# A change to a kernel

A Trainium2 kernel in raw Bass. Each change is traced through the code before it is run; then its result is given, and at the end why.

## The inputs

From the reference program:

~~~python
kernel_name = 'mk_vit_tower_d2_tok_img256_r4_5aeefe'
~~~

The reference program's inputs, by name, type and shape:

~~~text
x: float32 [128, 1, 84, 84]
L0_tok_weight: float32 [1600, 64]
L0_tok_bias: float32 [64]
L0_attn_Wq: float32 [64, 64]
L0_attn_Wk: float32 [64, 64]
L0_attn_Wv: float32 [64, 64]
L0_ffn_hl_w: float32 [4, 16, 64]
L0_ffn_hl_b: float32 [4, 16]
L0_ffn_wq: float32 [4, 4, 16, 16]
L0_ffn_wk: float32 [4, 16, 16]
L0_ffn_wv: float32 [4, 16, 16]
L0_ffn_gate_w: float32 [4, 4, 64]
L0_ffn_gate_b: float32 [4, 4]
L0_ffn_ln_g: float32 [16]
L0_ffn_ln_b: float32 [16]
L0_ffn_fc1_w: float32 [16, 16]
L0_ffn_fc1_b: float32 [16]
L0_ffn_fc2_w: float32 [16, 16]
L0_ffn_fc2_b: float32 [16]
L0_ffn_fnorm_g: float32 [16]
L0_ffn_fnorm_b: float32 [16]
L0_ffn_fgate_w: float32 [4, 64]
L1_attn_Wq: float32 [64, 64]
L1_attn_bq: float32 [64]
L1_attn_Wk: float32 [64, 64]
L1_attn_bk: float32 [64]
L1_attn_Wv: float32 [64, 64]
L1_attn_bv: float32 [64]
L1_attn_Wo: float32 [64, 64]
L1_attn_bo: float32 [64]
L1_ffn_W1: float32 [64, 256]
L1_ffn_b1: float32 [256]
L1_ffn_Wg: float32 [256, 8]
L1_ffn_bg: float32 [8]
L1_ffn_Wd: float32 [8, 256, 64]
L1_ffn_bd: float32 [8, 64]
~~~

## The kernel

This version passes the check below. Parts that the changes do not touch are left out, as marked.

~~~python
import concourse.bass as bass
from concourse import mybir
from contextlib import ExitStack
B, S, D = 128, 5, 64
PH, PW, SW = 64, 25, 12
PAIRS = (SW * (S - 1) + PW + 1) // 2
STEPS = SW // 2
NH, DH, NE = 4, 16, 4
NC = NE * NH
HID, E = 256, 8
KC = HID // 128
EPS, EPS_FFN = 1e-5, 1e-8
S0 = 3
S1 = S - S0
WARM_GATES = 42
WN = E * D + E
VW = 2 * D + NH
FW = VW + NE * NC
HALF = E // 2 * D
WA_N = E + HALF
POOL_TOKENS, ACT_TOKEN, DVE_TOKEN = (0, 2), 3, 1
XCHUNKS = [(7, 9), (9, 12), (12, 18), (18, 24), (24, 30), (30, PAIRS), (0, 4), (4, 7)]
W_LAST = 2 * 2 * D
W_AT = [W_LAST + D, 0, 2 * D] + [W_LAST + D + 2 * D * (j - 2) for j in range(3, STEPS)]
WSPLIT = W_LAST
def table(*entries):
    at, found = 0, {}
    for name, count in entries:
        found[name] = (at, count)
        at += count
    return found, at
TOKB, N_TOKB = table(("tok_b", S * D), ("ones", 128))
WA, N_WA = table(("q", D), ("k", D), ("v", D), ("centre", D))
WB, N_WB = table(("hl_t", D + 1), ("hl", D), ("centre", D), ("mean", NH), ("bd_vt", D), ("bd_g", NE * NC), ("bd_q", NE * D),
                 ("bd_k", D), ("fc1", D), ("fc2", D), ("ln_g", 1), ("ln_b", 1), ("fn_g", 1), ("fn_b", 1),
                 ("fg_block", NH * NH), ("fg_t", NH))
WC, N_WC = table(("q", D), ("k", D), ("bk", 1), ("bq", 1), ("v", D), ("bv", 1), ("o_t", D), ("bo", D),
                 ("ones", 128), ("w1", HID))
ROWS, N_ROWS = table(("gate_b", NC), ("bg", E), ("first", E), ("ln_g", D), ("ln_b", D),
                     ("fn_g", D), ("fn_b", D))
def vit_tower_kernel(nc: bass.Bass, x: bass.AP, w_tok: bass.AP, tokb: bass.AP, ident_in: bass.AP, wa: bass.AP,
# ... lines 42 to 44 left out
    ALU = mybir.AluOpType
    ACT = mybir.ActivationFunctionType
    X = mybir.AxisListType.X
    ctx = ExitStack()
    with ctx:
        def sb(name, shape, dt=fp32):
            return ctx.enter_context(nc.sbuf_tensor(name, shape, dt))
        def sem(name):
            return ctx.enter_context(nc.semaphore(name))
# ... lines 54 to 56 left out
        ident = sb("ident", [128, 128])
# ... lines 58 to 77 left out
        h = sb("h", [B, S, D])
        hb = sb("hb", [B, S, D])
        st = sb("st", [B, S, 6])
        ag = sb("ag", [B, S, 2])
        lnv = sb("lnv", [B, S])
        rstd = sb("rstd", [B, S])
        rr = sb("rr", [B, S, S])
        ab = sb("ab", [B, S])
        ab2 = sb("ab2", [B, S])
        abst = sb("abst", [B, S, S])
        xc = sb("xc", [B, S, D])
        xa = sb("xa", [B, S, D])
        aT = sb("aT", [D + 1, S, B])
        q_hi = sb("q_hi", [B, S1, D])
        v_sb = sb("v_sb", [B, S, D])
        ab_sb = sb("ab_sb", [B, S, 2])
        prod = sb("prod", [B, S, S, D])
        pvp = sb("pvp", [B, S, S, D])
        sc = sb("sc", [B, S, S])
        mx = sb("mx", [B, S])
        p = sb("p", [B, S, S])
        sm = sb("sm", [B, S])
        att = sb("att", [B, S0, D])
        sxv = sb("sxv", [B, S, VW])
        gt = sb("gt", [B, S, NE * NC])
        sxc = sb("sxc", [NH, S, D])
        resid = sb("resid", [B, S, D])
        fq_hi = sb("fq_hi", [B, S1, NE * D])
        fprod = [sb(f"fprod{s}", [B, s + 1, NE * D]) for s in range(S)]
        fs = sb("fs", [B, S, S, NC])
# ... lines 108 to 166 left out
        psum = ctx.enter_context(nc.psum_tensor("psum", [128, 8, 512], fp32))
        bank = [psum[:, i, :] for i in range(8)]
        def part(tile, tab, name, n=None):
            a, c = tab[name]
            return tile[0:n, a:a + c] if n else tile[:, a:a + c]
# ... lines 172 to 177 left out
        wc_in = sem("wc_in")
        rows_in = sem("rows_in")
        onehot_in = sem("onehot_in")
        bd_in = sem("bd_in")
        gate_rows_in = sem("gate_rows_in")
        wd_in = sem("wd_in")
        idle_ready = sem("idle_ready")
        tok_done = sem("tok_done")
        h_ready = sem("h_ready")
        h_hi_mm = sem("h_hi_mm")
        h_hi = sem("h_hi")
        var_ready = sem("var_ready")
        rstd_ready = sem("rstd_ready")
        xa_lo = sem("xa_lo")
        xa_hi = sem("xa_hi")
        turned_lo = sem("turned_lo")
        turned_hi = sem("turned_hi")
        aT_lo = sem("aT_lo")
        aT_hi = sem("aT_hi")
        prep_mm = sem("prep_mm")
        prep_cp = sem("prep_cp")
        qv_hi_mm = sem("qv_hi_mm")
        qv_lo_mm = sem("qv_lo_mm")
        prod_lo = sem("prod_lo")
        q_hi_ready = sem("q_hi_ready")
        v_ready = sem("v_ready")
        v_ab = sem("v_ab")
        sprod_hi = sem("sprod_hi")
        hb_ready = sem("hb_ready")
        p_ready = sem("p_ready")
        pvp_hi = sem("pvp_hi")
        sc_ready = sem("sc_ready")
        exp_ready = sem("exp_ready")
        sxv_mm = sem("sxv_mm")
        fq_mm = sem("fq_mm")
        sxv_act = sem("sxv_act")
        sxv_dve = sem("sxv_dve")
        fq_ready = sem("fq_ready")
        fprod_ready = sem("fprod_ready")
        pads_ready = sem("pads_ready")
# ... lines 218 to 262 left out
        def over(ap, n, at):
            shape = list(ap.shape)
            return ap.unsqueeze(at).broadcast_to(shape[:at] + [n] + shape[at:])
        LO, HI = slice(0, S0), slice(S0, S)
        def gate_products(engine, s):
            n = (s + 1) * NE
            return engine.tensor_tensor(gprod[s][:, 0:n, :].rearrange("b k (f h) -> b k f h", h=NH),
                                        gt[:, 0:s + 1, :].rearrange("b t (e f h) -> b (t e) f h", e=NE, h=NH),
                                        over(fp[:, s, 0:s + 1, :].rearrange("b t (e h) -> b (t e) h", h=NH), NE, 2),
                                        ALU.mult)
        def mixed_products(engine, t):
            return engine.tensor_tensor(mixp[:, t, t:S, :].rearrange("b s (n d) -> b s n d", n=NH),
                                        over(sxv[:, t, D:2 * D].rearrange("b (n d) -> b n d", n=NH), S - t, 1),
                                        over(pc[:, t:S, t, :], DH, 3), ALU.mult)
        @block.sync
        def _(sp):
            def load_x(m):
                a, b = XCHUNKS[m]
                sp.dma_start(x_sb[:, a:b, :], x[:, a:b, :]).then_inc(x_in[m], 16)
# ... lines 282 to 287 left out
            for m in range(3, len(XCHUNKS)):
                load_x(m)
            sp.dma_start(ident[:, :], ident_in).then_inc(ident_in_s, 16)
            sp.dma_start(wb_sb[:, :], wb).then_inc(wb_in, 16)
            sp.dma_start(wc_sb[:, :], wc).then_inc(wc_in, 16)
# ... lines 293 to 296 left out
            sp.dma_start(wd_sb[:, :, :], wd).then_inc(wd_in, 16)
            for i, (a, b) in enumerate(((0, S - 1), (S - 1, S))):
                sp.wait_ge(fin_ready, i + 1)
                sp.dma_start(out[:, a:b, :], fin[:, a:b, :]).then_inc(out_done[i], 16)
            for i in range(2):
                sp.wait_ge(out_done[i], 16)
        @block.gpsimd
        def _(pool):
            G = nc.gpsimd
            MUL = ALU.mult
            pool.dma_start(tokb_sb[:, :], tokb).then_inc(tokb_in, 16)
            def attention(k, src):
                pool.wait_ge(h_ready, 2 * k - 1)
                pool.wait_ge(q_hi_ready, k)
                for s in range(S1):
                    last = G.tensor_tensor(prod[:, S0 + s, :, :], over(q_hi[:, s, :], S, 1), src[:, :, :], MUL)
                last.then_inc(sprod_hi, 1)
                if k == 2:
                    G.tensor_tensor(hb[:, :, :], h[:, :, :], over(a1_c[:, 1:1 + D], S, 1), ALU.add).then_inc(hb_ready, 1)
                pool.wait_ge(v_ready, k)
                pool.wait_ge(p_ready, k)
                for s in range(S0, S):
                    last = G.tensor_tensor(pvp[:, s, :, :], v_sb[:, :, :], over(p[:, s, :], D, 2), MUL)
                last.then_inc(pvp_hi, 1)
            attention(1, h)
            pool.wait_ge(rows_in, 16)
            for s in range(S):
                last = G.tensor_copy(gprod[s][:, (s + 1) * NE, :], part(rows_sb, ROWS, "gate_b"))
            last.then_inc(gate_b_ready, 1)
            pool.wait_ge(sxv_act, 2)
            pool.wait_ge(sxv_dve, 1)
            for i, s in enumerate((4, 3)):
                n = s + 1
                pool.wait_ge(fq_ready, i + 1)
                G.tensor_tensor(fprod[s][:, :, :].rearrange("b t (e c) -> b t e c", e=NE),
                                over(fq_hi[:, s - S0, :].rearrange("b (e c) -> b e c", e=NE), n, 1),
                                over(sxv[:, 0:n, 0:D], NE, 2), MUL).then_inc(fprod_ready, 1)
            G.tensor_scalar(iszero[:, :, :], sxv[:, :, 0:D], 0.0, None, ALU.is_equal).then_inc(iszero_ready, 1)
            pool.wait_ge(g_ready, 1)
            pool.wait_ge(fp_ready, 1)
            gate_products(G, 4).then_inc(gprod_ready, 1)
            pool.wait_ge(pc_ready, 1)
            for t in (2, 3, 4):
                mixed_products(G, t).then_inc(mixp_pool, 1)
            pool.wait_ge(gained, 1)
            pool.wait_ge(rstd_ready, 4)
            G.tensor_tensor(xh[:, :, :], f1g[:, :, :].rearrange("b s (n d) -> b (s n) d", n=NH),
                            over(rs[:, :], DH, 2), MUL).then_inc(pool_step, 1)
            pool.wait_ge(pool_step, 1)
            G.tensor_tensor(fo[:, :, :], xh[:, :, :].rearrange("b (s n) d -> b s (n d)", n=NH),
                            over(part(rows_sb, ROWS, "fn_b"), S, 1), ALU.add).then_inc(fo_ready, 1)
            attention(2, h)
            pool.wait_ge(wsel_ready, 1)
            pool.wait_ge(y_first_in, 1)
            for half in range(2):
                if half == 1:
                    pool.wait_ge(y_second_in, 1)
                e = slice(half * E // 2, (half + 1) * E // 2)
                for i, s in enumerate(POOL_TOKENS):
# ... lines 356 to 358 left out
        def _(pe):
            def mm(o, lhsT, rhs, start=True, stop=True, **k):
                return nc.tensor.matmul(o, lhsT, rhs, start=start, stop=stop, **k)
            def keep_warm(n, spare=7):
                for _ in range(n):
                    mm(bank[spare][:, :], idle[:, :], idle[:, 0:1].broadcast_to([128, 512]))
            def turn(k, src, wait_lo, n_lo, wait_hi, n_hi, hi_first=False):
                for lo in ((False, True) if hi_first else (True, False)):
                    pe.wait_ge(*((wait_lo, n_lo) if lo else (wait_hi, n_hi)))
                    for s in range(S)[LO if lo else HI]:
                        o = bank[1][0:D, s * B:(s + 1) * B] if lo else bank[2][0:D, (s - S0) * B:(s - S0 + 1) * B]
                        last = nc.tensor.transpose(o, src[:, s, :], ident[:, :])
                    last.then_inc(turned_lo if lo else turned_hi, 1)
            def attention(k, w, extra):
                n = 2 * D + extra
                pe.wait_ge(aT_hi, [0, 1, 5][k])
                for s in range(S0, S):
                    last = mm(bank[4][:, (s - S0) * n:(s - S0 + 1) * n], aT[0:D, s, :], w[:, 0:n])
                last.then_inc(qv_hi_mm, 1)
                pe.wait_ge(aT_lo, [0, 1, 5][k])
                for s in range(S0):
                    last = mm(bank[3][:, s * n:(s + 1) * n], aT[0:D, s, :], w[:, 0:n])
                last.then_inc(qv_lo_mm, 1)
            def attended_hi(k, residual):
                hi = bank[2][:, 0:S1 * D]
                mm(hi, ident[:, :], residual[:, HI, :], stop=False)
                pe.wait_ge(pvp_hi, k)
                for t in range(S):
                    last = mm(hi, ident[:, :], pvp[:, HI, t, :], start=False, stop=(t == S - 1))
                last.then_inc(h_hi_mm, 1)
            pe.wait_ge(idle_ready, 1)
            keep_warm(7)
            h_ps = bank[0]
            centre = part(wa_sb, WA, "centre")
            pe.wait_ge(wt_in[0], 16)
            order = [q for a, b in XCHUNKS for q in range(a, b)]
            chunk = {a: m for m, (a, _) in enumerate(XCHUNKS)}
            for i, q in enumerate(order):
                m, j = divmod(q, STEPS)
                if q in chunk:
# ... lines 399 to 451 left out
            mm(bank[0][:, 193:193 + D], part(wc_sb, WC, "bv", D).broadcast_to([D, B]), part(wc_sb, WC, "o_t", D),
               stop=False)
            mm(bank[0][:, 193:193 + D], part(wc_sb, WC, "ones", 1), part(wc_sb, WC, "bo", 1), start=False)
            mm(bank[0][:, 300:300 + NH], part(wb_sb, WB, "fn_b", D).broadcast_to([D, B]),
               part(wb_sb, WB, "fg_t", D)).then_inc(prep_mm, 1)
            keep_warm(2)
            pe.wait_ge(prep_cp, 6)
            mm(bank[0][0:D, 0:D], a1_t1[:, :], centre)
            mm(bank[0][0:D, D:2 * D + 2], centre, a1_y[:, :]).then_inc(prep_mm, 1)
            keep_warm(4)
            pe.wait_ge(prep_cp, 7)
            mm(bank[0][0:D, 0:D], a1_u[:, :], centre).then_inc(prep_mm, 1)
            keep_warm(6)
            attended_hi(1, h)
            keep_warm(10)
            turn(2, xa, xa_lo, 1, xa_hi, 1)
            keep_warm(1)
            pe.wait_ge(prep_cp, 5)
            pe.wait_ge(aT_lo, 2)
            for s in range(S):
                if s == S0:
                    pe.wait_ge(aT_hi, 2)
                last = mm(bank[3 + s // 2][:, (s % 2) * FW:(s % 2 + 1) * FW], aT[:, s, :], wf[:, 0:FW])
                if s in (1, 3, 4):
                    last.then_inc(sxv_mm, 1)
            for s, o in ((4, bank[6][:, 0:NE * D]), (0, bank[0][:, 0:NE * D]), (1, bank[0][:, NE * D:2 * NE * D]),
                         (3, bank[1][:, 0:NE * D]), (2, bank[2][:, 0:NE * D])):
                if s == 0:
                    pe.wait_ge(prep_cp, 8)
                mm(o, aT[:, s, :], wf[:, FW:FW + NE * D]).then_inc(fq_mm, 1)
            for s in range(S):
                last = mm(bank[7][0:NH, s * D:(s + 1) * D], aT[:, s, 0:NH], wf[:, FW + NE * D:])
# ... lines 484 to 507 left out
            pe.wait_ge(aT_lo, 3)
            mm(bank[3][0:D, 0:S0 * B], fc1, aT[:, LO, :]).then_inc(fc1_ready, 1)
            pe.wait_ge(aT_hi, 3)
            mm(bank[4][0:D, 0:S1 * B], fc1, aT[:, HI, :]).then_inc(fc1_ready, 1)
            pe.wait_ge(f1_ready, 1)
            for rows, bk in ((LO, 5), (HI, 6)):
                mm(bank[bk][:, 0:(rows.stop - rows.start) * D], ident[:, :], f1[:, rows, :], stop=False,
                   skip_group_check=True)
            for i, (rows, bk) in enumerate(((LO, 5), (HI, 6))):
# ... lines 517 to 519 left out
                last.then_inc(fc2_ready, 1)
            keep_warm(4)
            yc_s = yc[:, :, :].rearrange("b (s n) d -> b s (n d)", n=NH)
            turn(4, yc_s, yc_ready, 1, yc_ready, 2)
            keep_warm(1)
            pe.wait_ge(aT_lo, 4)
            for s in range(S):
                if s == S0:
                    pe.wait_ge(aT_hi, 4)
                last = mm(bank[0][:, s * NC:(s + 1) * NC], aT[0:D, s, :], fgw[:, :])
            last.then_inc(fgl_mm, 1)
            keep_warm(14)
            turn(5, h, h_ready, 3, h_ready, 3, hi_first=True)
            keep_warm(2)
            attention(2, a1_w, 2)
            keep_warm(26)
            pe.wait_ge(hb_ready, 1)
            attended_hi(2, hb)
            keep_warm(2)
            pe.wait_ge(h_ready, 4)
            pe.wait_ge(h_hi, 2)
            mm(bank[7][:, 0:S * D], ident[:, :], h[:, :, :], stop=False)
            keep_warm(5, spare=0)
            turn(6, xa, xa_lo, 3, xa_hi, 3)
            keep_warm(1, spare=0)
            w1 = WC["w1"][0]
            pe.wait_ge(aT_lo, 6)
            for c in range(KC):
                mm(bank[3 + c][:, 0:S0 * B], wc_sb[:, w1 + c * 128:w1 + (c + 1) * 128], aT[:, LO, :]).then_inc(w1_ready, 1)
            pe.wait_ge(aT_hi, 6)
            for c in range(KC):
                mm(bank[5 + c][:, 0:S1 * B], wc_sb[:, w1 + c * 128:w1 + (c + 1) * 128], aT[:, HI, :]).then_inc(w1_ready, 1)
            pe.wait_ge(wd_in, 16)
            def output(o, s, a, b, start=True):
                for c in range(KC):
                    last = mm(o, gT[:, c, s, :], wd_sb[:, c, a:b], start=(start and c == 0), stop=(c == KC - 1),
                              skip_group_check=not start)
                return last
            for s in range(S):
                if s in (0, S0):
                    pe.wait_ge(gT_ready, 2 if s == 0 else 4)
                output(bank[1 + s][:, 0:WA_N], s, 0, WA_N).then_inc(y_first, 1)
            output(bank[6][:, 0:HALF], DVE_TOKEN, WA_N, WN).then_inc(y_dve, 1)
# ... lines 563 to 569 left out
            turned_w = bank[1 + POOL_TOKENS[-1]][0:S * E, WA_N:WA_N + B]
            nc.tensor.transpose(turned_w, wsel[:, :, :].rearrange("b s e -> b (s e)"), ident[:, :]).then_inc(wsel_turned, 1)
            pe.wait_ge(yprod_act, 1)
            output(bank[1 + ACT_TOKEN][:, 0:HALF], ACT_TOKEN, WA_N, WN).then_inc(y_act, 1)
            output(bank[7][:, S * D:(S + 1) * D], S - 1, WN - D, WN, start=False)
            pe.wait_ge(wselT_ready, 1)
            pe.wait_ge(bd_in, 16)
            mm(bank[7][:, 0:S * D], wselT[:, :], bd_sb[:, :], start=False).then_inc(y_last, 1)
        @block.scalar
        def _(act):
            A = nc.scalar
            steps = [0]
            def inverse_std(k, out_, tmp, var, scale, eps):
                act.wait_ge(var_ready, k)
                A.activation(tmp, var, ACT.Ln, bias=eps[:, :], scale=scale).then_inc(act_step, 1)
                steps[0] += 1
                act.wait_ge(act_step, steps[0])
                A.activation(out_, tmp, ACT.Exp, scale=-0.5).then_inc(rstd_ready, 1)
            def evacuate(lo, k, g=None, b=None):
                act.wait_ge(turned_lo if lo else turned_hi, k)
                n = S0 if lo else S1
                src = bank[1 if lo else 2][0:D, 0:n * B].rearrange("d (s b) -> d s b", b=B)
                dst = aT[0:D, LO if lo else HI, :]
                if g is None:
                    A.copy(dst, src).then_inc(aT_lo if lo else aT_hi, 1)
                else:
                    A.activation(dst, src, ACT.Identity, scale=g, bias=b).then_inc(aT_lo if lo else aT_hi, 1)
            def exponent(k, out_, in_, scale=1.0):
                act.wait_ge(sc_ready, k)
                A.activation(out_, in_, ACT.Exp, scale=scale).then_inc(exp_ready, 1)
            def attention(k, k_var, extra):
                evacuate(False, [0, 1, 5][k])
                evacuate(True, [0, 1, 5][k])
                n = 2 * D + extra
                hi = bank[4][:, 0:S1 * n].rearrange("b (s c) -> b s c", c=n)
                lo = bank[3][:, 0:S0 * n].rearrange("b (s c) -> b s c", c=n)
                act.wait_ge(qv_hi_mm, k)
                A.copy(q_hi[:, :, :], hi[:, :, 0:D]).then_inc(q_hi_ready, 1)
                if k == 1:
                    A.preload_act_table_set("natural_log_exp_and_others")
                inverse_std(k_var, rstd[:, :], lnv[:, :], ag[:, :, 1], 1.0, c_eps)
                act.wait_ge(rstd_ready, k_var)
                for s in range(S0, S):
                    A.activation(v_sb[:, s, :], hi[:, s - S0, D:2 * D], ACT.Copy, scale=rstd[:, s:s + 1])
                if extra:
                    A.copy(ab_sb[:, HI, :], hi[:, :, 2 * D:n])
                act.wait_ge(prod_lo, k)
                if extra:
                    A.copy(ab_sb[:, LO, :], lo[:, :, 2 * D:n]).then_inc(v_ab, 1)
                for s in range(S0):
                    last = A.activation(v_sb[:, s, :], lo[:, s, D:2 * D], ACT.Copy, scale=rstd[:, s:s + 1])
                last.then_inc(v_ready, 1)
            def take_hi(k):
                act.wait_ge(h_hi_mm, k)
                A.copy(h[:, HI, :], bank[2][:, 0:S1 * D].rearrange("b (s d) -> b s d", d=D)).then_inc(h_hi, 1)
            A.preload_act_table_set("gelu_and_others")
            act.wait_ge(prep_mm, 1)
            A.copy(a0_t1[:, :], bank[3][0:D, 0:D]).then_inc(prep_cp, 1)
            act.wait_ge(prep_mm, 2)
            A.copy(a0_u[:, :], bank[3][0:D, 0:D]).then_inc(prep_cp, 1)
            act.wait_ge(prep_mm, 3)
            A.copy(a0_w[:, :], bank[3][0:D, 0:2 * D]).then_inc(prep_cp, 1)
            act.wait_ge(tok_done, 1)
            A.activation(h[:, :, :], bank[0][:, 0:S * D].rearrange("b (s d) -> b s d", d=D), ACT.Gelu).then_inc(h_ready, 1)
            act.wait_ge(prep_mm, 4)
            A.copy(f_r[:, :], bank[6][0:D, 0:FW - D + NE * D]).then_inc(prep_cp, 1)
            attention(1, 1, 0)
            act.wait_ge(prep_mm, 5)
            A.copy(wf[:, D:], bank[6][0:D + 1, 0:FW + NE * D])
            A.copy(wf[:, 0:D], part(wb_sb, WB, "hl")).then_inc(prep_cp, 1)
            act.wait_ge(prep_mm, 6)
            A.copy(a1_t1[:, :], bank[0][0:D, 0:D])
            A.copy(a1_y[:, :], bank[0][0:D, D:2 * D + 2])
            A.copy(a1_c[:, :], bank[0][:, 192:193 + D])
            A.copy(fgp[:, :, :, NH], over(bank[0][:, 300:300 + NH], S, 1)).then_inc(prep_cp, 1)
            exponent(1, p[:, :, :], sc[:, :, :])
            act.wait_ge(prep_mm, 7)
            A.copy(a1_w[:, D:], bank[0][0:D, D:2 * D + 2])
            A.copy(a1_u[:, :], bank[0][0:D, 0:D]).then_inc(prep_cp, 1)
            act.wait_ge(prep_mm, 8)
            A.copy(a1_w[:, 0:D], bank[0][0:D, 0:D])
            A.activation(fgw[:, :], part(wb_sb, WB, "fg_block", D), ACT.Copy,
                         scale=part(wb_sb, WB, "fn_g", D)).then_inc(prep_cp, 1)
            take_hi(1)
            inverse_std(2, rstd[:, :], lnv[:, :], ag[:, :, 1], 1.0, c_eps)
            evacuate(True, 2)
            act.wait_ge(sxv_mm, 2)
            sxv_b4 = bank[4][:, 0:2 * FW].rearrange("b (s c) -> b s c", c=FW)
            A.copy(sxv[:, 2:4, :], sxv_b4[:, :, 0:VW]).then_inc(sxv_act, 1)
            act.wait_ge(sxv_mm, 3)
            A.copy(sxv[:, 4, :], bank[5][:, 0:VW]).then_inc(sxv_act, 1)
            act.wait_ge(fq_mm, 1)
            A.copy(fq_hi[:, 1, :], bank[6][:, 0:NE * D]).then_inc(fq_ready, 1)
            A.copy(gt[:, 2:4, :], sxv_b4[:, :, VW:FW])
            A.copy(gt[:, 4, :], bank[5][:, VW:FW])
            act.wait_ge(fq_mm, 4)
            A.copy(fq_hi[:, 0, :], bank[1][:, 0:NE * D]).then_inc(fq_ready, 1)
            act.wait_ge(sxv_dve, 1)
            A.copy(gt[:, 0:2, :], bank[3][:, 0:2 * FW].rearrange("b (s c) -> b s c", c=FW)[:, :, VW:FW]
                   ).then_inc(g_ready, 1)
            act.wait_ge(sxc_mm, 1)
            A.copy(sxc[:, :, :], bank[7][0:NH, 0:S * D].rearrange("b (s d) -> b s d", s=S)).then_inc(sxc_ready, 1)
            act.wait_ge(resid_mm, 1)
            A.copy(resid[:, :, :], bank[5][:, 0:S * D].rearrange("b (s d) -> b s d", s=S)).then_inc(resid_ready, 1)
            exponent(2, fp[:, LO, 0:S0, :], fs[:, LO, 0:S0, :], scale=float(DH) ** 0.5)
            act.wait_ge(iszero_ready, 1)
            A.activation(iszero[:, :, :], iszero[:, :, :], ACT.Copy, accum_out=pads[:, :]).then_inc(pads_ready, 1)
            exponent(3, fp[:, HI, :, :], fs[:, HI, :, :], scale=float(DH) ** 0.5)
            exponent(4, gs[:, :, :], lb[:, :, :])
# ... lines 679 to 709 left out
            exponent(7, me[:, :, :], mt[:, :, :])
            def weigh(first, src):
                for e in range(E // 2):
                    last = A.activation(yprod[:, ACT_TOKEN, first + e, :], src[:, e * D:(e + 1) * D], ACT.Copy,
                                        scale=wsel[:, ACT_TOKEN, first + e:first + e + 1])
                return last
            act.wait_ge(wsel_ready, 1)
            weigh(0, bank[1 + ACT_TOKEN][:, E:WA_N]).then_inc(yprod_act, 1)
            act.wait_ge(y_pool, 1)
            A.copy(y_sb[:, :, 1, :], bank[0][:, 0:2 * HALF].rearrange("b (s c) -> b s c", s=2)).then_inc(y_second_in, 1)
            act.wait_ge(wsel_turned, 1)
            A.copy(wselT[:, :], bank[1 + POOL_TOKENS[-1]][0:S * E, WA_N:WA_N + B]).then_inc(wselT_ready, 1)
            act.wait_ge(y_act, 1)
            weigh(E // 2, bank[1 + ACT_TOKEN][:, 0:HALF]).then_inc(yprod_act, 1)
        @block.vector
        def _(dve):
            V = nc.vector
            MUL, ADD, SUB = ALU.mult, ALU.add, ALU.subtract
            steps = [0]
            def step(ins):
                steps[0] += 1
                ins.then_inc(dve_step, 1)
                return steps[0]
            def done(n):
                dve.wait_ge(dve_step, n)
            def link(ins):
                done(step(ins))
            V.memset(idle[:, :], 0.0).then_inc(idle_ready, 1)
            V.memset(aT[D:D + 1, :, :], 1.0)
            V.memset(hT[D:D + 1, :, :], 1.0)
            V.memset(fs[:, :, :, :], -1e30)
            V.memset(ones_col[:, :], 1.0)
            V.memset(c_eps[:, :], EPS)
            link(V.memset(c_epsf[:, :], EPS_FFN))
            def statistics(k_var, k_hi=0):
                for s in range(S):
                    if k_hi and s == S0:
                        dve.wait_ge(h_hi, k_hi)
                    last = V.bn_stats(st[:, s, :], h[:, s, :])
                link(last)
                for s in range(S):
                    last = V.bn_aggr(ag[:, s, :], st[:, s, :])
                last.then_inc(var_ready, 1)
                dve.wait_ge(var_ready, k_var)
            def normalise(k_var, k_hi):
                statistics(k_var, k_hi)
                link(V.tensor_tensor(xc[:, :, :], h[:, :, :], over(ag[:, :, 0], D, 2), SUB))
                dve.wait_ge(rstd_ready, k_var)
                V.tensor_tensor(xa[:, LO, :], xc[:, LO, :], over(rstd[:, LO], D, 2), MUL).then_inc(xa_lo, 1)
                V.tensor_tensor(xa[:, HI, :], xc[:, HI, :], over(rstd[:, HI], D, 2), MUL).then_inc(xa_hi, 1)
            def evacuate(lo, k):
                dve.wait_ge(turned_lo if lo else turned_hi, k)
                n = S0 if lo else S1
                V.tensor_copy(aT[0:D, LO if lo else HI, :],
                              bank[1 if lo else 2][0:D, 0:n * B].rearrange("d (s b) -> d s b", b=B)
                              ).then_inc(aT_lo if lo else aT_hi, 1)
            def attention(k, k_var, k_exp, residual):
                statistics(k_var)
                dve.wait_ge(qv_lo_mm, k)
                n = 2 * D if k == 1 else 2 * D + 2
                V.tensor_tensor(prod[:, LO, :, :],
                                over(bank[3][:, 0:S0 * n].rearrange("b (s c) -> b s c", c=n)[:, :, 0:D], S, 2),
                                over(h[:, :, :], S0, 1), MUL).then_inc(prod_lo, 1)
                dve.wait_ge(prod_lo, k)
                n_lo = step(V.tensor_reduce(sc[:, LO, :], prod[:, LO, :, :], X, ADD))
                dve.wait_ge(rstd_ready, k_var)
                n_rr = step(V.tensor_tensor(rr[:, :, :], over(rstd[:, :], S, 2), over(rstd[:, :], S, 1), MUL))
                if k == 2:
                    dve.wait_ge(v_ab, 1)
                    n = step(V.tensor_tensor(ab[:, :], ab_sb[:, :, 0], rstd[:, :], MUL))
                    n2 = step(V.tensor_tensor(ab2[:, :], ab_sb[:, :, 1], rstd[:, :], MUL))
                    done(n)
                    link(V.tensor_scalar(ab[:, :], ab[:, :], a1_c[:, 0:1], None, ADD))
                    n_rr = step(V.tensor_tensor(abst[:, :, :], over(ab[:, :], S, 2), over(ab2[:, :], S, 1), ADD))
                dve.wait_ge(sprod_hi, k)
                link(V.tensor_reduce(sc[:, HI, :], prod[:, HI, :, :], X, ADD))
                link(V.tensor_tensor(sc[:, :, :], sc[:, :, :], rr[:, :, :], MUL))
                if k == 2:
                    link(V.tensor_tensor(sc[:, :, :], sc[:, :, :], abst[:, :, :], ADD))
                link(V.tensor_reduce(mx[:, :], sc[:, :, :], X, ALU.max))
                V.tensor_tensor(sc[:, :, :], sc[:, :, :], over(mx[:, :], S, 2), SUB).then_inc(sc_ready, 1)
                dve.wait_ge(exp_ready, k_exp)
                link(V.tensor_reduce(sm[:, :], p[:, :, :], X, ADD))
                link(V.reciprocal(sm[:, :], sm[:, :]))
                scale = float(D) ** -0.5 if k == 1 else 1.0
                V.scalar_tensor_tensor(p[:, :, :], p[:, :, :], scale, over(sm[:, :], S, 2), MUL, MUL).then_inc(p_ready, 1)
                dve.wait_ge(p_ready, k)
                dve.wait_ge(v_ready, k)
                link(V.tensor_tensor(pvp[:, LO, :, :], over(v_sb[:, :, :], S0, 1), over(p[:, LO, :], D, 3), MUL))
                link(V.tensor_reduce(att[:, :, :], pvp[:, LO, :, :].rearrange("b s t d -> b s d t"), X, ADD))
                if k == 2:
                    dve.wait_ge(hb_ready, 1)
                return V.tensor_tensor(h[:, LO, :], residual[:, LO, :], att[:, :, :], ADD)
            dve.wait_ge(h_ready, 1)
            attention(1, 1, 1, h).then_inc(h_ready, 1)
            dve.wait_ge(h_ready, 2)
            normalise(2, 1)
            evacuate(False, 2)
            dve.wait_ge(sxv_mm, 1)
            V.tensor_copy(sxv[:, 0:2, :], bank[3][:, 0:2 * FW].rearrange("b (s c) -> b s c", c=FW)[:, :, 0:VW]
                          ).then_inc(sxv_dve, 1)
            dve.wait_ge(sxv_dve, 1)
            q4 = {0: bank[0][:, 0:NE * D], 1: bank[0][:, NE * D:2 * NE * D], 2: bank[2][:, 0:NE * D]}
            order = {0: 3, 1: 3, 2: 5}
# ... lines 814 to 822 left out
            def score_sums(s):
                return V.tensor_reduce(fs[:, s, 0:s + 1, :].rearrange("b t c -> b (t c)"),
                                       fprod[s][:, :, :].rearrange("b t (c d) -> b (t c) d", d=DH), X, ADD)
            blocks = ((LO, S0), (HI, S))
            def by_key(t, g):
                return t[:, blocks[g][0], 0:blocks[g][1], :].rearrange("b s t c -> b s c t")
            def key_max(g):
                return V.tensor_reduce(fm[:, blocks[g][0], :], by_key(fs, g), X, ALU.max)
            def less_max(g):
                rows, n = blocks[g]
                V.tensor_tensor(fs[:, rows, 0:n, :], fs[:, rows, 0:n, :], over(fm[:, rows, :], n, 2), SUB
                                ).then_inc(sc_ready, 1)
            def key_sum(g):
                return V.tensor_reduce(fr[:, blocks[g][0], :], by_key(fp, g), X, ADD)
            def inverse(g):
                return V.reciprocal(fr[:, blocks[g][0], :], fr[:, blocks[g][0], :])
            def normal(g):
                rows, n = blocks[g]
                return V.tensor_tensor(fp[:, rows, 0:n, :], fp[:, rows, 0:n, :], over(fr[:, rows, :], n, 2), MUL)
            def gate_sums(s):
                return V.tensor_reduce(lg[:, s, :], gprod[s][:, :, :].rearrange("b k c -> b c k"), X, ADD)
# ... lines 844 to 893 left out
            def fix(ins):
                fixes[0] += 1
                ins.then_inc(fix_step, 1)
                dve.wait_ge(fix_step, fixes[0])
# ... lines 898 to 920 left out
            def by_gate(t):
                return t[:, :, :].rearrange("b s (e h) -> b s e h", h=NH)
# ... lines 923 to 1013 left out
            done(n_fgp)
            link(V.tensor_reduce(fg[:, :, :], fgp[:, :, :, :], X, ADD))
            link(V.tensor_reduce(fgm[:, :], fg[:, :, :], X, ALU.max))
            V.tensor_tensor(fg[:, :, :], fg[:, :, :], over(fgm[:, :], NH, 2), SUB).then_inc(sc_ready, 1)
            dve.wait_ge(exp_ready, 5)
            link(V.tensor_reduce(fgr[:, :], fge[:, :, :], X, ADD))
            link(V.reciprocal(fgr[:, :], fgr[:, :]))
            link(V.tensor_tensor(fge[:, :, :], fge[:, :, :], over(fgr[:, :], NH, 2), MUL))
            dve.wait_ge(fo_ready, 1)
            fo3 = fo[:, :, :].rearrange("b s (n d) -> b (s n) d", n=NH)
            link(V.tensor_tensor(yc[:, :, :], fo3, over(fge[:, :, :].rearrange("b s n -> b (s n)"), DH, 2), MUL))
            V.tensor_tensor(h[:, :, :], h[:, :, :], yc[:, :, :].rearrange("b (s n) d -> b s (n d)", n=NH), ADD
                            ).then_inc(h_ready, 1)
            dve.wait_ge(h_ready, 3)
            attention(2, 5, 6, hb).then_inc(h_ready, 1)
            dve.wait_ge(h_ready, 4)
            normalise(6, 2)
            evacuate(True, 6)
            dve.wait_ge(y_first, S)
            dve.wait_ge(y_first_in, 1)
            V.tensor_tensor(ml[:, :, :], psum[:, 1:1 + S, 0:E], over(part(rows_sb, ROWS, "bg"), S, 1), ADD
                            ).then_inc(ml_ready, 1)
            dve.wait_ge(ml_ready, 1)
            link(V.tensor_reduce(mlm[:, :], ml[:, :, :], X, ALU.max))
            V.tensor_tensor(mt[:, :, :], ml[:, :, :], over(mlm[:, :], E, 2), SUB).then_inc(sc_ready, 1)
            dve.wait_ge(sc_ready, 7)
# ... lines 1040 to 1051 left out
            dve.wait_ge(wsel_ready, 1)
            def weigh(s, first, n, src):
                return step(V.tensor_tensor(yprod[:, s, first:first + n, :], src.rearrange("b (e c) -> b e c", e=n),
                                            over(wsel[:, s, first:first + n], D, 2), MUL))
            def expert_sums(s):
                return step(V.tensor_reduce(ysum[:, s, :], yprod[:, s, :, :].rearrange("b e c -> b c e"), X, ADD))
# ... lines 1058 to 1079 left out
def kernel(**inputs):
# ... lines 1081 to 1096 left out
    def heads(w):
        m = np.zeros((NH, w.shape[1], NH, w.shape[2]), f)
        for n in range(NH):
            m[n, :, n, :] = w[n]
        return m.reshape(NH * w.shape[1], NH * w.shape[2])
    def same(w):
        return heads(np.broadcast_to(w, (NH, DH, DH)))
    def row(a, b):
        return np.concatenate([a, b.reshape(1, -1)], axis=0)
    def pack(tab, n, rows, **blocks):
        a = np.zeros((rows, n), f)
        for name, block in blocks.items():
            block = block if block.ndim == 2 else block.reshape(-1, 1)
            a[:block.shape[0], tab[name][0]:tab[name][0] + block.shape[1]] = block
        return a
    def all_rows(v):
        return np.broadcast_to(v.reshape(1, -1), (128, v.size))
    tokb = pack(TOKB, N_TOKB, 1, tok_b=np.tile(i["L0_tok_bias"], S)[None], ones=np.ones((1, 128), f))
    wa = pack(WA, N_WA, D, q=i["L0_attn_Wq"], k=i["L0_attn_Wk"], v=i["L0_attn_Wv"].T,
              centre=(np.eye(D) - 1.0 / D).astype(f))
    hl, hb = i["L0_ffn_hl_w"].reshape(D, D), i["L0_ffn_hl_b"].reshape(-1)
# ... lines 1118 to 1127 left out
    wb = pack(WB, N_WB, D + 1, hl_t=np.concatenate([hl, hb[:, None]], axis=1), hl=row(hl.T, hb),
# ... lines 1129 to 1132 left out
              fc1=row(same(i["L0_ffn_fc1_w"].T), np.tile(i["L0_ffn_fc1_b"], NH)),
              fc2=row(same(i["L0_ffn_fc2_w"].T), np.tile(i["L0_ffn_fc2_b"], NH)),
              ln_g=np.tile(i["L0_ffn_ln_g"], NH), ln_b=np.tile(i["L0_ffn_ln_b"], NH),
              fn_g=np.tile(i["L0_ffn_fnorm_g"], NH), fn_b=np.tile(i["L0_ffn_fnorm_b"], NH),
# ... lines 1137 to 1140 left out
    rows = pack(ROWS, N_ROWS, 128, gate_b=all_rows(i["L0_ffn_gate_b"].T), bg=all_rows(i["L1_ffn_bg"]),
                first=all_rows(np.arange(E, 0, -1, dtype=f)),
                ln_g=all_rows(np.tile(i["L0_ffn_ln_g"], NH)), ln_b=all_rows(np.tile(i["L0_ffn_ln_b"], NH)),
                fn_g=all_rows(np.tile(i["L0_ffn_fnorm_g"], NH)), fn_b=all_rows(np.tile(i["L0_ffn_fnorm_b"], NH)))
# ... lines 1145 to 1152 left out
    for name, a in (("x", x), ("w_tok", tok), ("tokb", tokb), ("ident", np.eye(128, dtype=f)), ("wa", wa), ("wb", wb),
# ... lines 1154 to 1156 left out
        args.append(nc.dram_tensor(f"in_{name}", a.shape, _mybir.dt.from_np(a.dtype), kind="ExternalInput").ap())
    args.append(nc.dram_tensor("out_0", (B, S, D), _mybir.dt.from_np(np.dtype(f)), kind="ExternalOutput").ap())
# ... lines 1159 to 1162 left out
~~~

## The check

Each version is built for the chip and then run in the instruction-level simulator with its race detector on. The run must end, and the outputs must be finite and agree with the reference within bounds. A version can fail by a data race, a semaphore race, a deadlock, NaN or inf, wrong values, a read of memory that it has not written, or a refusal by the build. The simulator fills memory that was never written with NaN and refuses most reads of bytes that still belong to an earlier tile.

## Change 1, to the kernel above

~~~diff
--- before.py
+++ after.py
@@ -12,6 +12,8 @@
 EPS, EPS_FFN = 1e-5, 1e-8
 S0 = 3
 S1 = S - S0
+SQ = S0 - 1
+KEYS = (slice(0, S0), slice(S0, S))
 WARM_GATES = 42
 WN = E * D + E
 VW = 2 * D + NH
@@ -88,7 +90,7 @@
         xc = sb("xc", [B, S, D])
         xa = sb("xa", [B, S, D])
         aT = sb("aT", [D + 1, S, B])
-        q_hi = sb("q_hi", [B, S1, D])
+        q_sb = sb("q_sb", [B, S - SQ, D])
         v_sb = sb("v_sb", [B, S, D])
         ab_sb = sb("ab_sb", [B, S, 2])
         prod = sb("prod", [B, S, S, D])
@@ -184,7 +186,9 @@
         idle_ready = sem("idle_ready")
         tok_done = sem("tok_done")
         h_ready = sem("h_ready")
+        h_lo_mm = sem("h_lo_mm")
         h_hi_mm = sem("h_hi_mm")
+        h_hi_used = sem("h_hi_used")
         h_hi = sem("h_hi")
         var_ready = sem("var_ready")
         rstd_ready = sem("rstd_ready")
@@ -197,14 +201,18 @@
         prep_mm = sem("prep_mm")
         prep_cp = sem("prep_cp")
         qv_hi_mm = sem("qv_hi_mm")
+        qv_sq_mm = sem("qv_sq_mm")
         qv_lo_mm = sem("qv_lo_mm")
         prod_lo = sem("prod_lo")
         q_hi_ready = sem("q_hi_ready")
+        q_lo_ready = sem("q_lo_ready")
         v_ready = sem("v_ready")
         v_ab = sem("v_ab")
         sprod_hi = sem("sprod_hi")
+        sprod_sq = sem("sprod_sq")
         hb_ready = sem("hb_ready")
         p_ready = sem("p_ready")
+        pvp_lo = sem("pvp_lo")
         pvp_hi = sem("pvp_hi")
         sc_ready = sem("sc_ready")
         exp_ready = sem("exp_ready")
@@ -308,16 +316,18 @@
             def attention(k, src):
                 pool.wait_ge(h_ready, 2 * k - 1)
                 pool.wait_ge(q_hi_ready, k)
-                for s in range(S1):
-                    last = G.tensor_tensor(prod[:, S0 + s, :, :], over(q_hi[:, s, :], S, 1), src[:, :, :], MUL)
+                for s in range(S0, S):
+                    last = G.tensor_tensor(prod[:, s, :, :], over(q_sb[:, s - SQ, :], S, 1), src[:, :, :], MUL)
                 last.then_inc(sprod_hi, 1)
+                pool.wait_ge(q_lo_ready, k)
+                G.tensor_tensor(prod[:, SQ, :, :], over(q_sb[:, 0, :], S, 1), src[:, :, :], MUL).then_inc(sprod_sq, 1)
                 if k == 2:
                     G.tensor_tensor(hb[:, :, :], h[:, :, :], over(a1_c[:, 1:1 + D], S, 1), ALU.add).then_inc(hb_ready, 1)
                 pool.wait_ge(v_ready, k)
                 pool.wait_ge(p_ready, k)
-                for s in range(S0, S):
-                    last = G.tensor_tensor(pvp[:, s, :, :], v_sb[:, :, :], over(p[:, s, :], D, 2), MUL)
-                last.then_inc(pvp_hi, 1)
+                for keys in KEYS:
+                    G.tensor_tensor(pvp[:, HI, keys, :], over(v_sb[:, keys, :], S1, 1), over(p[:, HI, keys], D, 3), MUL
+                                    ).then_inc(pvp_hi, 1)
             attention(1, h)
             pool.wait_ge(rows_in, 16)
             for s in range(S):
@@ -376,15 +386,22 @@
                     last = mm(bank[4][:, (s - S0) * n:(s - S0 + 1) * n], aT[0:D, s, :], w[:, 0:n])
                 last.then_inc(qv_hi_mm, 1)
                 pe.wait_ge(aT_lo, [0, 1, 5][k])
-                for s in range(S0):
+                mm(bank[5][:, 0:n], aT[0:D, SQ, :], w[:, 0:n]).then_inc(qv_sq_mm, 1)
+                for s in range(SQ):
                     last = mm(bank[3][:, s * n:(s + 1) * n], aT[0:D, s, :], w[:, 0:n])
                 last.then_inc(qv_lo_mm, 1)
-            def attended_hi(k, residual):
-                hi = bank[2][:, 0:S1 * D]
+            def attended(k, residual):
+                lo, hi = bank[1][:, 0:S0 * D], bank[2][:, 0:S1 * D]
+                mm(lo, ident[:, :], residual[:, LO, :], stop=False)
                 mm(hi, ident[:, :], residual[:, HI, :], stop=False)
-                pe.wait_ge(pvp_hi, k)
-                for t in range(S):
-                    last = mm(hi, ident[:, :], pvp[:, HI, t, :], start=False, stop=(t == S - 1))
+                pe.wait_ge(pvp_lo, k)
+                for t in range(S)[KEYS[1]]:
+                    last = mm(lo, ident[:, :], pvp[:, LO, t, :], start=False, stop=(t == S - 1))
+                last.then_inc(h_lo_mm, 1)
+                for i, keys in enumerate(KEYS):
+                    pe.wait_ge(pvp_hi, 2 * k - 1 + i)
+                    for t in range(S)[keys]:
+                        last = mm(hi, ident[:, :], pvp[:, HI, t, :], start=False, stop=(t == S - 1))
                 last.then_inc(h_hi_mm, 1)
             pe.wait_ge(idle_ready, 1)
             keep_warm(7)
@@ -461,8 +478,8 @@
             keep_warm(4)
             pe.wait_ge(prep_cp, 7)
             mm(bank[0][0:D, 0:D], a1_u[:, :], centre).then_inc(prep_mm, 1)
-            keep_warm(6)
-            attended_hi(1, h)
+            keep_warm(1)
+            attended(1, h)
             keep_warm(10)
             turn(2, xa, xa_lo, 1, xa_hi, 1)
             keep_warm(1)
@@ -532,9 +549,9 @@
             turn(5, h, h_ready, 3, h_ready, 3, hi_first=True)
             keep_warm(2)
             attention(2, a1_w, 2)
-            keep_warm(26)
+            keep_warm(22)
             pe.wait_ge(hb_ready, 1)
-            attended_hi(2, hb)
+            attended(2, hb)
             keep_warm(2)
             pe.wait_ge(h_ready, 4)
             pe.wait_ge(h_hi, 2)
@@ -602,9 +619,12 @@
                 evacuate(True, [0, 1, 5][k])
                 n = 2 * D + extra
                 hi = bank[4][:, 0:S1 * n].rearrange("b (s c) -> b s c", c=n)
-                lo = bank[3][:, 0:S0 * n].rearrange("b (s c) -> b s c", c=n)
+                token_sq = bank[5][:, 0:n]
+                lo = bank[3][:, 0:SQ * n].rearrange("b (s c) -> b s c", c=n)
                 act.wait_ge(qv_hi_mm, k)
-                A.copy(q_hi[:, :, :], hi[:, :, 0:D]).then_inc(q_hi_ready, 1)
+                A.copy(q_sb[:, S0 - SQ:, :], hi[:, :, 0:D]).then_inc(q_hi_ready, 1)
+                act.wait_ge(qv_sq_mm, k)
+                A.copy(q_sb[:, 0, :], bank[5][:, 0:D]).then_inc(q_lo_ready, 1)
                 if k == 1:
                     A.preload_act_table_set("natural_log_exp_and_others")
                 inverse_std(k_var, rstd[:, :], lnv[:, :], ag[:, :, 1], 1.0, c_eps)
@@ -613,14 +633,17 @@
                     A.activation(v_sb[:, s, :], hi[:, s - S0, D:2 * D], ACT.Copy, scale=rstd[:, s:s + 1])
                 if extra:
                     A.copy(ab_sb[:, HI, :], hi[:, :, 2 * D:n])
+                    A.copy(ab_sb[:, SQ, :], token_sq[:, 2 * D:n])
+                A.activation(v_sb[:, SQ, :], token_sq[:, D:2 * D], ACT.Copy, scale=rstd[:, SQ:SQ + 1])
                 act.wait_ge(prod_lo, k)
                 if extra:
-                    A.copy(ab_sb[:, LO, :], lo[:, :, 2 * D:n]).then_inc(v_ab, 1)
-                for s in range(S0):
+                    A.copy(ab_sb[:, 0:SQ, :], lo[:, :, 2 * D:n]).then_inc(v_ab, 1)
+                for s in range(SQ):
                     last = A.activation(v_sb[:, s, :], lo[:, s, D:2 * D], ACT.Copy, scale=rstd[:, s:s + 1])
                 last.then_inc(v_ready, 1)
             def take_hi(k):
                 act.wait_ge(h_hi_mm, k)
+                act.wait_ge(h_hi_used, k)
                 A.copy(h[:, HI, :], bank[2][:, 0:S1 * D].rearrange("b (s d) -> b s d", d=D)).then_inc(h_hi, 1)
             A.preload_act_table_set("gelu_and_others")
             act.wait_ge(prep_mm, 1)
@@ -743,16 +766,24 @@
             link(V.memset(c_epsf[:, :], EPS_FFN))
             def statistics(k_var, k_hi=0):
                 for s in range(S):
-                    if k_hi and s == S0:
-                        dve.wait_ge(h_hi, k_hi)
-                    last = V.bn_stats(st[:, s, :], h[:, s, :])
-                link(last)
+                    src = h[:, s, :]
+                    if k_hi and s >= S0:
+                        if s == S0:
+                            dve.wait_ge(h_hi_mm, k_hi)
+                        src = bank[2][:, (s - S0) * D:(s - S0 + 1) * D]
+                    last = V.bn_stats(st[:, s, :], src)
+                if k_hi:
+                    last.then_inc(h_hi_used, 1)
+                    dve.wait_ge(h_hi_used, k_hi)
+                else:
+                    link(last)
                 for s in range(S):
                     last = V.bn_aggr(ag[:, s, :], st[:, s, :])
                 last.then_inc(var_ready, 1)
                 dve.wait_ge(var_ready, k_var)
             def normalise(k_var, k_hi):
                 statistics(k_var, k_hi)
+                dve.wait_ge(h_hi, k_hi)
                 link(V.tensor_tensor(xc[:, :, :], h[:, :, :], over(ag[:, :, 0], D, 2), SUB))
                 dve.wait_ge(rstd_ready, k_var)
                 V.tensor_tensor(xa[:, LO, :], xc[:, LO, :], over(rstd[:, LO], D, 2), MUL).then_inc(xa_lo, 1)
@@ -763,15 +794,15 @@
                 V.tensor_copy(aT[0:D, LO if lo else HI, :],
                               bank[1 if lo else 2][0:D, 0:n * B].rearrange("d (s b) -> d s b", b=B)
                               ).then_inc(aT_lo if lo else aT_hi, 1)
-            def attention(k, k_var, k_exp, residual):
+            def attention(k, k_var, k_exp):
                 statistics(k_var)
                 dve.wait_ge(qv_lo_mm, k)
                 n = 2 * D if k == 1 else 2 * D + 2
-                V.tensor_tensor(prod[:, LO, :, :],
-                                over(bank[3][:, 0:S0 * n].rearrange("b (s c) -> b s c", c=n)[:, :, 0:D], S, 2),
-                                over(h[:, :, :], S0, 1), MUL).then_inc(prod_lo, 1)
+                V.tensor_tensor(prod[:, 0:SQ, :, :],
+                                over(bank[3][:, 0:SQ * n].rearrange("b (s c) -> b s c", c=n)[:, :, 0:D], S, 2),
+                                over(h[:, :, :], SQ, 1), MUL).then_inc(prod_lo, 1)
                 dve.wait_ge(prod_lo, k)
-                n_lo = step(V.tensor_reduce(sc[:, LO, :], prod[:, LO, :, :], X, ADD))
+                V.tensor_reduce(sc[:, 0:SQ, :], prod[:, 0:SQ, :, :], X, ADD)
                 dve.wait_ge(rstd_ready, k_var)
                 n_rr = step(V.tensor_tensor(rr[:, :, :], over(rstd[:, :], S, 2), over(rstd[:, :], S, 1), MUL))
                 if k == 2:
@@ -782,7 +813,9 @@
                     link(V.tensor_scalar(ab[:, :], ab[:, :], a1_c[:, 0:1], None, ADD))
                     n_rr = step(V.tensor_tensor(abst[:, :, :], over(ab[:, :], S, 2), over(ab2[:, :], S, 1), ADD))
                 dve.wait_ge(sprod_hi, k)
-                link(V.tensor_reduce(sc[:, HI, :], prod[:, HI, :, :], X, ADD))
+                V.tensor_reduce(sc[:, HI, :], prod[:, HI, :, :], X, ADD)
+                dve.wait_ge(sprod_sq, k)
+                link(V.tensor_reduce(sc[:, SQ, :], prod[:, SQ, :, :], X, ADD))
                 link(V.tensor_tensor(sc[:, :, :], sc[:, :, :], rr[:, :, :], MUL))
                 if k == 2:
                     link(V.tensor_tensor(sc[:, :, :], sc[:, :, :], abst[:, :, :], ADD))
@@ -795,13 +828,16 @@
                 V.scalar_tensor_tensor(p[:, :, :], p[:, :, :], scale, over(sm[:, :], S, 2), MUL, MUL).then_inc(p_ready, 1)
                 dve.wait_ge(p_ready, k)
                 dve.wait_ge(v_ready, k)
-                link(V.tensor_tensor(pvp[:, LO, :, :], over(v_sb[:, :, :], S0, 1), over(p[:, LO, :], D, 3), MUL))
-                link(V.tensor_reduce(att[:, :, :], pvp[:, LO, :, :].rearrange("b s t d -> b s d t"), X, ADD))
-                if k == 2:
-                    dve.wait_ge(hb_ready, 1)
-                return V.tensor_tensor(h[:, LO, :], residual[:, LO, :], att[:, :, :], ADD)
+                V.tensor_tensor(pvp[:, LO, KEYS[1], :], over(v_sb[:, KEYS[1], :], S0, 1), over(p[:, LO, KEYS[1]], D, 3),
+                                MUL).then_inc(pvp_lo, 1)
+                link(V.tensor_tensor(pvp[:, LO, KEYS[0], :], over(v_sb[:, KEYS[0], :], S0, 1),
+                                     over(p[:, LO, KEYS[0]], D, 3), MUL))
+                link(V.tensor_reduce(att[:, :, :], pvp[:, LO, KEYS[0], :].rearrange("b s t d -> b s d t"), X, ADD))
+                dve.wait_ge(h_lo_mm, k)
+                return V.tensor_tensor(h[:, LO, :], bank[1][:, 0:S0 * D].rearrange("b (s d) -> b s d", d=D),
+                                       att[:, :, :], ADD)
             dve.wait_ge(h_ready, 1)
-            attention(1, 1, 1, h).then_inc(h_ready, 1)
+            attention(1, 1, 1).then_inc(h_ready, 1)
             dve.wait_ge(h_ready, 2)
             normalise(2, 1)
             evacuate(False, 2)
@@ -1025,7 +1061,7 @@
             V.tensor_tensor(h[:, :, :], h[:, :, :], yc[:, :, :].rearrange("b (s n) d -> b s (n d)", n=NH), ADD
                             ).then_inc(h_ready, 1)
             dve.wait_ge(h_ready, 3)
-            attention(2, 5, 6, hb).then_inc(h_ready, 1)
+            attention(2, 5, 6).then_inc(h_ready, 1)
             dve.wait_ge(h_ready, 4)
             normalise(6, 2)
             evacuate(True, 6)
~~~

### Trace

1. Hunks in order.
   - Constants: `SQ = 2`, `KEYS = (0:3, 3:5)`.
   - Buffers: `q_hi` [B,2,64] becomes `q_sb` [B,3,64], 256 more bytes per partition.
   - Semaphores: `h_lo_mm`, `h_hi_used`, `qv_sq_mm`, `q_lo_ready`, `sprod_sq`, `pvp_lo` are new.
   - Pool `attention`: also forms `prod` row 2; `pvp` HI is made in two key groups, two increments of `pvp_hi`.
   - PE `attention`: token 2 goes to bank 5, tokens 0 and 1 to bank 3. `attended` builds bank 1 (LO) and bank 2 (HI).
   - PE warm counts: 6 to 1 and 26 to 22.
   - ACT `attention`: copies bank 5 to `q_sb[:, 0]`, `v_sb[:, 2]`, `ab_sb[:, 2]`. `take_hi` adds a wait on `h_hi_used`.
   - DVE `statistics`: reads HI rows from bank 2. `normalise` waits on `h_hi`.
   - DVE `attention`: covers rows 0 and 1, splits `pvp` LO by keys, adds bank 1 to `att`; the `residual` argument and the `hb_ready` wait go.

2. Is every byte of `q_sb` written before it is read? ACT writes `q_sb[:, S0 - SQ:, :]`, rows 1 and 2, from a [B,2,64] source, and row 0 from `bank[5][:, 0:D]`. Pool reads `q_sb[:, s - SQ, :]` for s = 3, 4, rows 1 and 2, after `q_hi_ready` k, then row 0 after `q_lo_ready` k. Both rounds agree. Pool's operands are all in SBUF.

3. Does bank 5 clash? At k=1, n=128; at k=2, n=130, both inside 512 columns. PE increments `qv_sq_mm` on the bank-5 matmul and ACT waits for k before `A.copy(q_sb[:, 0, :], ...)`. The later reads, `v_sb[:, SQ]` and `ab_sb[:, SQ]`, follow on ACT. The next printed PE write of bank 5 is token 4 in the `wf` loop, behind `pe.wait_ge(aT_lo, 2)`, which ACT's `evacuate(True, 2)` raises after those reads on a strict FIFO queue. At k=2 the earlier contents are the fc2 result; `turn(4, yc_s, yc_ready, ...)` follows from it, and its consumers are partly left out. The next write is w1 chunk 0 HI behind `aT_hi` 6, downstream of this attention. The prep lines around the first attention are left out too; the printed prep copies read banks 3, 6 and 0, not 5.

4. Can ACT and PE stall around `qv_sq_mm`? PE order is `aT_hi`, HI matmuls, `aT_lo`, bank 5, bank 3. ACT evacuates both halves before its waits, so PE gets both. DVE's `prod_lo` needs only `qv_lo_mm`. No cycle.

5. `v_sb[:, SQ]` now precedes `act.wait_ge(prod_lo, k)`. Does it overwrite values still read at k=2? First-round readers are DVE and Pool; Pool's products reached PE through `pvp_hi`, then `h_hi_mm` 1, then ACT's `take_hi(1)`. DVE's first-round reads precede its `var_ready` 5. Scale `rstd[:, SQ]` is ready after `act.wait_ge(rstd_ready, k_var)`. `v_ready` is still on the last activation. `ab_sb` rows 3–4, 2 and 0–1 are all written by the instruction carrying `v_ab`. Closed.

6. Scores on DVE: rows 0–1 reduce after `prod_lo`, rows 3–4 after `sprod_hi`, row 2 after `sprod_sq`, and the last is linked. The first two no longer carry their own step. Is that enough before `sc * rr`? The queue is FIFO and the linked reduce is the last of three on the same engine, so waiting for it covers the earlier two; the `bn_stats` loop relies on the same completion order. `step` returns totals at build time, so removing one shifts every later number consistently. `n_lo` has no printed reader.

7. `pvp` shapes. Pool: output [B,2,3,64] then [B,2,2,64]; `over(v_sb[:, keys, :], 2, 1)` and `over(p[:, HI, keys], 64, 3)` match, with three free dimensions as in `mixed_products`. `pvp_hi` reaches 1, 2 in round one and 3, 4 in round two; PE waits `2 * k - 1 + i`: 1, 2, then 3, 4. Can the second increment fill the first wait? The Trainium skill's GPSIMD page says each core finishes its share of N before N+1 and an instruction completes when all eight cores are done, so the first completion comes no later than the second. Keys 0–2 are complete at the odd value.

8. `attended`, bank 1: `mm(lo, ident, residual[:, LO, :], stop=False)` sets 192 columns, then t = 3, 4 add, stop at 4 with `h_lo_mm`. Bank 2 takes 128 columns, then t = 0, 1, 2 and 3, 4. Do the two open groups clear each other's bits? The skill's PSUM page limits a first matmul's clearing to one 2 KiB bank; these are two banks. The warm matmuls around `attended` use bank 7 and do not fall between. Old contents, the transposes, were evacuated before `aT_lo` and `aT_hi` k, which PE awaited.

9. Sum for LO: residual plus keys 3–4 in PSUM, and `att` from keys 0–2. No key is missing or doubled. DVE reads one PSUM input after `dve.wait_ge(h_lo_mm, k)`.

10. `h` being overwritten: DVE's write of `h[:, LO]` is after `h_lo_mm`, so PE's residual read at k=1 is over; Pool's reads of `h` ended before `sprod_sq`. At k=2 the removed `hb_ready` wait guarded DVE's read of `hb` and Pool's read of `h`. DVE no longer reads `hb`, and PE waits `hb_ready` before raising `h_lo_mm` 2, so the order survives.

11. Bank 2 has two readers. DVE reads it after `h_hi_mm`, its last `bn_stats` raises `h_hi_used`, and ACT waits `act.wait_ge(h_hi_used, k)` before copying. The reads are serialised. PE rewrites bank 1 after `xa_lo` and bank 2 after `xa_hi`; both follow DVE's `dve.wait_ge(h_hi, k_hi)`, hence ACT's copy. `xc` reads `h` HI after that same wait. Values in bank 2 equal what lands in `h`.

12. Round waits as a cycle? At k=1: ACT does `exponent(1)`, `prep_cp` 7, PE's prep 8, ACT's prep 8, then `take_hi(1)`. DVE meanwhile raises `pvp_lo`; PE reaches `attended(1)` after `prep_cp` 7 and raises `h_lo_mm`; DVE finishes LO, waits `h_hi_mm`, raises `h_hi_used`; ACT copies. `inverse_std(2)` waits `var_ready` 2, which needs nothing further from ACT. At k=2 `take_hi(2)` is left out (partly left out: kernel), though the passing waits on `h_hi` 2 need it; with it, `h_hi_used` reaches 2 the same way.

13. `pvp` LO rewritten at k=2: PE's first read ended at `h_lo_mm` 1, awaited by DVE. Closed.

14. Weighing: no certain or possible fault was found. The riskiest new access is the second reader of bank 2, closed by `act.wait_ge(h_hi_used, k)`. The remaining doubt is bank 5 use in left-out lines. A pass is forecast.

Verdict before the run: it passes the check (chance of passing: 86 in 100).

### Result

The version passed the check.

## Why change 1 passed

A near version failed with a data race:

~~~text
PsumBankConflict: PSUM bank conflict (core 0): Activation READ(psum) and the earlier DVE READ(psum) both use PSUM bank 3, partitions 0-31, and nothing orders them: the earlier instruction is DVE instruction #18 and engine Activation is only synchronized with DVE instructions through #1.
Prior Instruction I-729 : DVE TensorTensor wait:S[qv_lo_mm]>=1 out=[dt.float32@prod_set:[[1600, 128], [1, 640]]] in=[dt.float32@psum_set+1536:[[4096, 128], [128, 2], [0, 5], [1, 64]], dt.float32@h_set:[[320, 128], [0, 2], [1, 320]]] op=AluOpType.mult  update:S[prod_lo]++1
[cut]
~~~

From that version to this one (the hunks that bear on the fault; 2 others are left out):

~~~diff
--- before.py
+++ after.py
@@ -201,4 +202,5 @@
         prep_cp = sem("prep_cp")
         qv_hi_mm = sem("qv_hi_mm")
+        qv_sq_mm = sem("qv_sq_mm")
         qv_lo_mm = sem("qv_lo_mm")
         prod_lo = sem("prod_lo")
@@ -385,5 +387,6 @@
                 last.then_inc(qv_hi_mm, 1)
                 pe.wait_ge(aT_lo, [0, 1, 5][k])
-                for s in range(S0):
+                mm(bank[5][:, 0:n], aT[0:D, SQ, :], w[:, 0:n]).then_inc(qv_sq_mm, 1)
+                for s in range(SQ):
                     last = mm(bank[3][:, s * n:(s + 1) * n], aT[0:D, s, :], w[:, 0:n])
                 last.then_inc(qv_lo_mm, 1)
@@ -617,9 +620,10 @@
                 n = 2 * D + extra
                 hi = bank[4][:, 0:S1 * n].rearrange("b (s c) -> b s c", c=n)
-                lo = bank[3][:, 0:S0 * n].rearrange("b (s c) -> b s c", c=n)
+                token_sq = bank[5][:, 0:n]
+                lo = bank[3][:, 0:SQ * n].rearrange("b (s c) -> b s c", c=n)
                 act.wait_ge(qv_hi_mm, k)
                 A.copy(q_sb[:, S0 - SQ:, :], hi[:, :, 0:D]).then_inc(q_hi_ready, 1)
-                act.wait_ge(qv_lo_mm, k)
-                A.copy(q_sb[:, 0, :], lo[:, SQ, 0:D]).then_inc(q_lo_ready, 1)
+                act.wait_ge(qv_sq_mm, k)
+                A.copy(q_sb[:, 0, :], bank[5][:, 0:D]).then_inc(q_lo_ready, 1)
                 if k == 1:
                     A.preload_act_table_set("natural_log_exp_and_others")
@@ -630,12 +634,15 @@
                 if extra:
                     A.copy(ab_sb[:, HI, :], hi[:, :, 2 * D:n])
+                    A.copy(ab_sb[:, SQ, :], token_sq[:, 2 * D:n])
+                A.activation(v_sb[:, SQ, :], token_sq[:, D:2 * D], ACT.Copy, scale=rstd[:, SQ:SQ + 1])
                 act.wait_ge(prod_lo, k)
                 if extra:
-                    A.copy(ab_sb[:, LO, :], lo[:, :, 2 * D:n]).then_inc(v_ab, 1)
-                for s in range(S0):
+                    A.copy(ab_sb[:, 0:SQ, :], lo[:, :, 2 * D:n]).then_inc(v_ab, 1)
+                for s in range(SQ):
                     last = A.activation(v_sb[:, s, :], lo[:, s, D:2 * D], ACT.Copy, scale=rstd[:, s:s + 1])
                 last.then_inc(v_ready, 1)
             def take_hi(k):
                 act.wait_ge(h_hi_mm, k)
+                act.wait_ge(h_hi_used, k)
                 A.copy(h[:, HI, :], bank[2][:, 0:S1 * D].rearrange("b (s d) -> b s d", d=D)).then_inc(h_hi, 1)
             A.preload_act_table_set("gelu_and_others")
~~~

The place most likely to break is bank 3: DVE reads q of the low tokens there for `prod`, while ACT needs token `SQ`'s q for Pool before DVE has finished. Here PE puts that token in its own bank, `mm(bank[5][:, 0:n], aT[0:D, SQ, :], w[:, 0:n]).then_inc(qv_sq_mm, 1)`, and ACT copies from `bank[5][:, 0:D]` after `act.wait_ge(qv_sq_mm, k)`. ACT's remaining bank 3 reads stay behind `act.wait_ge(prod_lo, k)`, which the DVE product raises.

The near version waited for `qv_lo_mm` and copied `lo[:, SQ, 0:D]` from bank 3. DVE's product waits for the same semaphore, so nothing ordered the two reads. The message names I-729, the DVE product with `update:S[prod_lo]++1`, against an Activation read of bank 3. The Activation instruction is cut; likely it is that copy, the one ACT read of bank 3 in this attention that preceded the `prod_lo` wait.

The rule comes from the message and the Trainium skill's PSUM page: two engines on one bank and quadrant collide, reads against reads included. The kernel before change 1 copied q only from bank 4 and read `lo` after `prod_lo`.

`h_hi_used` similarly separates the two readers of bank 2; the near version's `take_hi` lacked the wait for it, and no run shows a bank 2 failure.

The trace in hindsight. The forecast was right. Steps 3 and 4 decided it: token 2 in bank 5, its own semaphore, no cycle; step 11 closed bank 2. The trace never asked whether ACT and DVE still meet in bank 3, the near version's fault, though `act.wait_ge(prod_lo, k)` closes it, so the main risk was closed only in part.

Step 8 is false in "were evacuated before `aT_lo` and `aT_hi` k": the waits take `[0, 1, 5][k]`, so 5 in round two.

Steps 3 and 12 rested on left-out lines for bank 5's earlier readers and `take_hi(2)`. The pass settles both for the simulator. A chip run is not run.

To carry over. When an engine is given an earlier read of a PSUM bank that another engine also reads, check that a semaphore orders the two reads or that the data sits in another bank; a shared wait on the producing matmul does not order them.
